# A change to a kernel

A Trainium2 kernel in raw Bass. Each change is traced through the code before it is run; then its result is given, and at the end why.

## The inputs

From the reference program:

~~~python
kernel_name = 'mk_decoder_preln_d1_seqx_r8_33bf95'
~~~

The reference program's inputs, by name, type and shape:

~~~text
x: float32 [16, 56, 256]
ctx_2048: float32 [16, 1500, 256]
L0_attn_W_Q: float32 [16, 256, 128]
L0_attn_W_K: float32 [16, 256, 128]
L0_attn_W_V: float32 [16, 256, 128]
L0_attn_W_O: float32 [16, 128, 256]
L0_attn_b_Q: float32 [16, 128]
L0_attn_b_K: float32 [16, 128]
L0_attn_b_V: float32 [16, 128]
L0_attn_b_O: float32 [256]
L0_xattn_ln_w: float32 [256]
L0_xattn_ln_b: float32 [256]
L0_xattn_wq: float32 [2048, 256]
L0_xattn_wq_scale: float32 []
L0_xattn_q_in_scale: float32 [256]
L0_xattn_wqx: float32 [2048, 256]
L0_xattn_wqx_scale: float32 []
L0_xattn_qx_in_scale: float32 [256]
L0_xattn_wk: float32 [1024, 256]
L0_xattn_wk_scale: float32 []
L0_xattn_k_in_scale: float32 [256]
L0_xattn_wv: float32 [1024, 256]
L0_xattn_wv_scale: float32 []
L0_xattn_v_in_scale: float32 [256]
L0_xattn_w_kv_x: float32 [2048, 256]
L0_xattn_qln_w: float32 [128]
L0_xattn_qln_b: float32 [128]
L0_xattn_kln_w: float32 [128]
L0_xattn_kln_b: float32 [128]
L0_xattn_qxln_w: float32 [128]
L0_xattn_qxln_b: float32 [128]
L0_xattn_kxln_w: float32 [128]
L0_xattn_kxln_b: float32 [128]
L0_xattn_wproj: float32 [256, 4096]
L0_xattn_proj_w_scale: float32 []
L0_xattn_proj_in_scale: float32 []
L0_xattn_proj_smooth: float32 [4096]
L0_ffn_norm_w: float32 [256]
L0_ffn_gate_w: float32 [16, 256]
L0_ffn_gate_b: float32 [16]
L0_ffn_w1: float32 [16, 512, 256]
L0_ffn_b1: float32 [16, 512]
L0_ffn_w2: float32 [16, 256, 256]
L0_ffn_b2: float32 [16, 256]
~~~

## The kernel

This version passes the check below. Parts that the changes do not touch are left out, as marked.

~~~python
from contextlib import ExitStack
import numpy as np
import concourse.bass as bass
from concourse import mybir
F32 = mybir.dt.float32
F32R = mybir.dt.float32r
BF16 = mybir.dt.bfloat16
U16 = mybir.dt.uint16
ALU = mybir.AluOpType
ACT = mybir.ActivationFunctionType
AX_X = mybir.AxisListType.X
B, S, C = 16, 56, 256
SC = 1500
NH, G, D = 16, 8, 128
HPG = NH // G
KC = C // 128
# ... lines 17 to 20 left out
CH = 512
TT_C, NT_C = 125, 12
E, I, TOPK = 16, 256, 4
# ... lines 24 to 28 left out
V_LNW, V_LNB, V_QS, V_KS, V_QXS, V_VS, V_NW = 0, 2, 4, 6, 8, 10, 12
V_QLW, V_QLB, V_KLW, V_KLB, V_QXLW, V_QXLB, V_KXLW, V_KXLB = 14, 15, 16, 17, 18, 19, 20, 21
V_SQ, V_SK, V_SQX, V_SV, V_SPW, V_SPI = 22, 23, 24, 25, 26, 27
# ... lines 32 to 44 left out
        self.sem = nc.alloc_semaphore(name)
# ... lines 46 to 66 left out
def normalise_phase(nc, k, mode):
    with Phase(nc) as ctx:
        ctx.callback(ctx.clear)
        def sb(name, shape, dt=F32):
            return ctx.enter_context(nc.sbuf_tensor(f"{mode}_{name}", shape, dt))
# ... lines 72 to 93 left out
        with nc.Block() as block:
# ... lines 95 to 102 left out
            def _(dve):
                link = Chain(dve, dve_step)
                def norm(r, dst, src, scale_only=False):
# ... lines 106 to 117 left out
                    dve.sem_inc(pow_in.sem, 1)
# ... lines 119 to 128 left out
                if mode == "attn":
                    norm(0, xn, k.x)
                    dve.sem_inc(normed.sem, 1)
# ... lines 132 to 134 left out
                elif mode == "xattn":
                    norm(0, xn, k.x)
                    norm(1, xn, xn)
                    dve.sem_inc(normed.sem, 1)
# ... lines 139 to 148 left out
                else:
                    norm(0, k.xh, k.x)
                    norm(1, xn, k.xh, scale_only=True)
                    dve.sem_inc(normed.sem, 1)
# ... lines 153 to 162 left out
            def _(act):
                for j in range(4):
# ... lines 165 to 170 left out
                    elif mode == "xattn":
                        ins = act.activation(dst, src, ACT.Identity, scale=k.vec[:, V_LNW + c:V_LNW + c + 1],
                                             bias=k.vec[:, V_LNB + c:V_LNB + c + 1])
                    else:
                        ins = act.mul(dst, src, k.vec[:, V_NW + c:V_NW + c + 1])
# ... lines 176 to 189 left out
def attention_phase(nc, k):
    NTC = 4
    NCH = 6
    NST = 2
    with Phase(nc) as ctx:
        ctx.callback(ctx.clear)
        def sb(name, shape, dt=F32):
            return ctx.enter_context(nc.sbuf_tensor(f"a_{name}", shape, dt))
        def bank(name, shape):
            return ctx.enter_context(nc.psum_tensor(f"a_{name}", shape, F32))
        def sig(name, per_unit=1):
            return Signal(nc, ctx, f"a_{name}", 2 * per_unit)
        w_raw = [sb(f"w_raw{j}", [128, KC, CH]) for j in range(NST)]
# ... lines 203 to 211 left out
        v = sb("v", [T2, HH, D])
# ... lines 213 to 224 left out
        w_loaded = [sig(f"w_loaded{j}") for j in range(NST)]
# ... lines 226 to 229 left out
        cosined, cross_done, tok_done = sig("cosined", NTC), sig("cross_done", NTC), sig("tok_done", NTC)
        turned, turned_read = sig("turned", NTC), sig("turned_read", NTC)
# ... lines 232 to 238 left out
        wait, there = pipe.wait, pipe.there
        def first(i, m):
            return isinstance(i, int) and i == 0 and m == 0
        with nc.Block() as block:
            @block.sync
            def _(sp):
                for c in range(2 * NCH):
                    if c >= NST:
                        old = c - NST
                        sp.wait_ge(w_lo_done[old // NCH].sem, old % NCH + 1)
                    sp.dma_start(w_raw[c % NST][:], k.d_attn_w[c // NCH, c % NCH]).then_inc(w_loaded[c % NST].sem, 16)
# ... lines 250 to 252 left out
            def weight_hi(act, c):
                act.wait_ge(w_loaded[c % NST].sem, 16 * (c // NST + 1))
                act.activation(w_hi[:, c], w_raw[c % NST][:], ACT.Copy).then_inc(w_hi_done.sem, 1)
            def weight_lo(eng, c):
                eng.wait_ge(w_hi_done.sem, c + 1)
                eng.tensor_tensor(w_lo[:, c], w_raw[c % NST][:], w_hi[:, c].bitcast(F32),
                                  ALU.subtract).then_inc(w_lo_done[c // NCH].sem, 1)
            @block.scalar
            def _(act):
                for c in range(NCH):
                    weight_hi(act, c)
                def body(i):
# ... lines 265 to 275 left out
                    def unturn(m, c):
# ... lines 277 to 280 left out
                        wait(act, turned, i, NTC * m + c + 1)
# ... lines 282 to 296 left out
                    for m in range(2):
# ... lines 298 to 312 left out
                        if first(i, m):
                            for c in range(NTC, NCH):
# ... lines 315 to 317 left out
            def _(pool):
                def body(i):
                    def cross(m, c):
# ... lines 321 to 323 left out
                        wait(pool, tok_done, i, NTC * m + c - 1)
                        src = biased[c % 2][:].rearrange("p (h e two) -> p h e two", h=4, two=2)
                        dst = crossed[c % 2][:].rearrange("p (h e two) -> p h e two", h=4, two=2)
                        sin = k.sin[:, 0:D // 2].unsqueeze(1).to_broadcast([T2, 4, D // 2])
                        nsin = k.sin[:, D // 2:D].unsqueeze(1).to_broadcast([T2, 4, D // 2])
                        pool.tensor_tensor(dst[:, :, :, 0], src[:, :, :, 1], nsin, ALU.mult)
                        pool.tensor_tensor(dst[:, :, :, 1], src[:, :, :, 0], sin, ALU.mult).then_inc(cross_done.sem, 1)
                        if first(i, m):
                            weight_lo(pool, NCH + c)
                    def weigh(m, s):
# ... lines 334 to 336 left out
                        pool.tensor_tensor(sc[s][:], sc[s][:], sm[:, s, :].unsqueeze(2).to_broadcast([T2, 4, T2]),
                                           ALU.mult).then_inc(weighed.sem, 1)
                    for m in range(2):
                        if m == 0 and there(i, 0):
                            wait(pool, xhi_done, i, 1)
                            pool.tensor_tensor(x_lo[:], k.xT[:, :, bass.ds(i * T2, T2)], x_hi[:].bitcast(F32),
                                               ALU.subtract).then_inc(xlo_done.sem, 1)
# ... lines 344 to 349 left out
                        if first(i, m):
                            for c in range(NTC, NCH):
# ... lines 352 to 354 left out
            def _(dve):
                dve.sem_inc(summed_read.sem, 1)
                for c in range(NCH):
                    weight_lo(dve, c)
                def body(i):
                    def add_bias(m, c, out):
                        wait(dve, projected, i, NCH * m + c + 1)
                        at = R_BQKV + (m * NCH + c) * CH
                        dve.tensor_tensor(out, pj[c % 2][:], k.rows[0:T2, at:at + CH], ALU.add).then_inc(bias_done.sem, 1)
                    def rotate(m, c):
# ... lines 365 to 368 left out
                        wait(dve, turned, i, NTC * m + c - 1)
                        cos = k.cos[:, :].unsqueeze(1).to_broadcast([T2, 4, D])
                        dve.tensor_tensor(tok[c % 2][:].rearrange("p (h e) -> p h e", h=4),
                                          biased[c % 2][:].rearrange("p (h e) -> p h e", h=4), cos,
                                          ALU.mult).then_inc(cosined.sem, 1)
                    def rotated(m, c):
                        if not there(i, m):
                            return
                        wait(dve, cosined, i, NTC * m + c + 1)
                        wait(dve, cross_done, i, NTC * m + c + 1)
                        dve.tensor_tensor(tok[c % 2][:], tok[c % 2][:], crossed[c % 2][:], ALU.add).then_inc(tok_done.sem, 1)
                    def values(m, s):
# ... lines 381 to 383 left out
                        add_bias(m, NTC + s, v[:, 4 * s:4 * s + 4, :].rearrange("p h e -> p (h e)"))
                    def mask(m, s):
# ... lines 386 to 389 left out
                        dve.tensor_tensor(sc[s][:], ps[s][:], k.cmask[:, :].unsqueeze(1).to_broadcast([T2, 4, T2]),
                                          ALU.mult).then_inc(masked.sem, 1)
                        wait(dve, masked, i, 2 * m + s + 1)
                        dve.tensor_reduce(mx[:, s, :], sc[s][:], AX_X, ALU.max,
                                          apply_absolute_value=True).then_inc(maxed.sem, 1)
                    def shift(m, s):
# ... lines 396 to 399 left out
                        dve.tensor_tensor(ab[s][:], ab[s][:], mx[:, s, :].unsqueeze(2).to_broadcast([T2, 4, T2]),
                                          ALU.subtract).then_inc(shifted.sem, 1)
                    def row_sums(m, s):
# ... lines 403 to 406 left out
                        dve.tensor_tensor(sc[s][:], ab[s][:], sg[s][:], ALU.mult).then_inc(sum_step.sem, 1)
                        wait(dve, sum_step, i, n + 1)
                        dve.tensor_reduce(sm[:, s, :], sc[s][:], AX_X, ALU.add,
                                          apply_absolute_value=True).then_inc(sum_step.sem, 1)
                        wait(dve, sum_step, i, n + 2)
                        dve.tensor_scalar(sm[:, s, :], sm[:, s, :], 1e-6, None, ALU.add).then_inc(sum_step.sem, 1)
                        wait(dve, sum_step, i, n + 3)
                        dve.reciprocal(sm[:, s, :], sm[:, s, :]).then_inc(inverted.sem, 1)
                    def add_up(m):
# ... lines 416 to 421 left out
                        dve.tensor_tensor(xp, po[:], xp, ALU.add).then_inc(summed_read.sem, 1)
# ... lines 423 to 442 left out
            def _(pe):
                def body(i):
                    def project(m, c):
                        if not there(i, m):
                            return
                        if isinstance(i, int) and i == 0:
                            pe.wait_ge(w_lo_done[m].sem, c + 1)
                        if m == 0 and c == 0:
                            wait(pe, xlo_done, i, 1)
                        wait(pe, bias_done, i, NCH * m + c - 1)
                        terms = [(x, w, kc) for kc in range(KC) for x, w in ((x_hi, w_hi), (x_hi, w_lo), (x_lo, w_hi))]
                        for n, (x, w, kc) in enumerate(terms):
                            ins = pe.matmul(pj[c % 2][:], x[:, kc, :], w[:, NCH * m + c, kc, :], start=n == 0,
                                            stop=n == len(terms) - 1)
                        ins.then_inc(projected.sem, 1)
                    def turn(m, c):
                        if not there(i, m):
                            return
                        wait(pe, tok_done, i, NTC * m + c + 1)
                        if c < 3:
                            wait(pe, turned_read, i, NTC * m + (c if c else -1))
                        else:
                            wait(pe, turned_read, i, NTC * m)
                            wait(pe, w_turned_read, i, 2 * m)
                        for h in range(4):
                            ins = pe.transpose(tp[c // 3][:, h, :], tok[c % 2][:, h * D:(h + 1) * D], k.ident[0:T2, 0:T2])
                        ins.then_inc(turned.sem, 1)
                    def turn_weights(m, s):
# ... lines 471 to 473 left out
                        if s == 0:
                            wait(pe, turned_read, i, NTC * (m + 1))
# ... lines 476 to 479 left out
                    def mix(m, s):
                        if not there(i, m):
                            return
                        wait(pe, w_turned_read, i, 2 * m + s + 1)
                        wait(pe, bias_done, i, NCH * (m + 1) if s else NCH * m + NTC + 1)
                        wait(pe, mixed_read, i, 2 * m + s)
                        for h in range(4):
                            ins = pe.matmul(pz[:, h, :], v[:, 4 * s + h, :], aT[s][:, h, :], start=True, stop=True)
                        ins.then_inc(mixed.sem, 1)
# ... lines 489 to 498 left out
                    def score(m):
                        if not there(i, m):
                            return
                        wait(pe, turned_read, i, NTC * (m + 1))
# ... lines 503 to 508 left out
                    for m in range(2):
                        if m == 0:
                            score(m - 1)
                        project(m, 0)
                        if m == 1:
                            score(m - 1)
                        project(m, 1)
                        sum_heads(m - 2, 0)
                        turn(m, 0)
                        project(m, 2)
                        project(m, 3)
# ... lines 520 to 522 left out
                        project(m, 4)
                        mix(m - 1, 0)
                        turn_weights(m - 1, 1)
                        turn(m, 2)
                        project(m, 5)
                        turn(m, 3)
                        mix(m - 1, 1)
# ... lines 530 to 532 left out
def xattn_phase(nc, k):
    NTC = 5
    NCH = 6
    NST = 3
    SRC = (0, 0, 1, 2, 2, 3)
    INS = (V_QS, V_QS, V_KS, V_QXS, V_QXS, V_VS)
    OUTS = (V_SQ, V_SQ, V_SK, V_SQX, V_SQX, V_SV)
    LNW = (V_QLW, V_QLW, V_KLW, V_QXLW, V_QXLW)
    with Phase(nc) as ctx:
        ctx.callback(ctx.clear)
        def sb(name, shape, dt=F32):
            return ctx.enter_context(nc.sbuf_tensor(f"b_{name}", shape, dt))
        def bank(name, shape):
            return ctx.enter_context(nc.psum_tensor(f"b_{name}", shape, F32))
        def sig(name, per_unit=1):
# ... lines 548 to 553 stand in the diff
        sq = [sb(f"sq{j}", [T2, CH]) for j in range(2)]
        ss = sb("ss", [T2, 4, 4])
        rs = sb("rs", [T2, 4, 4])
        mhalf = sb("mhalf", [T2, 4])
        tok = [sb(f"tok{j}", [T2, CH]) for j in range(2)]
        qkT = sb("qkT", [128, HH + 4, T2])
# ... lines 560 to 564 left out
        v = sb("v", [T2, 4, D])
# ... lines 566 to 573 left out
        pj = [bank(f"pj{j}", [T2, CH]) for j in range(3)]
        tp = [bank(f"tp{j}", [128, 4, T2]) for j in range(2)]
        ps = [bank(f"ps{j}", [T2, 4, T2]) for j in range(2)]
        pzb = bank("pz", [128, 512])
        pz = pzb[:, 0:4 * T2].rearrange("p (h t) -> p h t", h=4)
        pqb = pzb[0:T2, 4 * T2:4 * T2 + HH].rearrange("p (a g) -> p a g", a=HPG)
# ... lines 580 to 585 stand in the diff
        squared, sq_summed, vared, powed = sig("squared", NTC), sig("sq_summed", NTC), sig("vared", NTC), sig("powed", NTC)
        tok_done, turned, turned_read = sig("tok_done", NTC), sig("turned", NTC), sig("turned_read", NTC)
        qb_made, qb_done, qxs_done = sig("qb_made"), sig("qb_done"), sig("qxs_done")
        qx_hi_done, qx_lo_done, qx_stored = sig("qx_hi_done"), sig("qx_lo_done"), sig("qx_stored", 128)
        scored, masked, maxed, shifted = sig("scored", 2), sig("masked", 2), sig("maxed", 2), sig("shifted", 2)
        exped, row_summed, inverted, weighed = sig("exped", 2), sig("row_summed", 2), sig("inverted", 2), sig("weighed", 2)
# ... lines 592 to 596 left out
        wait, there = pipe.wait, pipe.there
        def first(i, m):
            return isinstance(i, int) and i == 0 and m == 0
        with nc.Block() as block:
            @block.sync
            def _(sp):
                for c in range(2 * NCH):
                    if c >= NST:
                        sp.wait_ge(w_lo_done.sem, c - NST + 1)
                    sp.dma_start(w_raw[c % NST][:], k.d_xattn_w[c // NCH, c % NCH]).then_inc(w_loaded[c % NST].sem, 16)
                def body(i):
                    def store_core(m):
# ... lines 609 to 612 left out
                        sp.sem_inc(dma_begun.sem, 1)
                        sp.dma_start(k.d_core[bass.ds(pair, 1), :, hh * HH:(hh + 1) * HH, :]
                                     .rearrange("a p h s -> p (a h) s"), cq[:]).then_inc(cq_stored.sem, 16)
                    def store_queries(m):
# ... lines 617 to 620 left out
                        sp.sem_inc(dma_begun.sem, 1)
                        wait(sp, qb_done, i, m + 1)
                        sp.sem_inc(dma_begun.sem, 1)
# ... lines 624 to 630 left out
                                             .rearrange("a s g -> (a s) g"),
                                             qb[b2 * S:(b2 + 1) * S, a, :]).then_inc(qx_stored.sem, 16)
                    for m in range(2):
                        store_queries(m - 1)
                        store_core(m - 1)
                pipe.run(sp, body)
# ... lines 637 to 646 stand in the diff
                    def square(m, c):
                        if not there(i, m):
                            return
                        wait(act, projected, i, NCH * m + c + 1)
                        wait(act, sq_summed, i, NTC * m + max(c - 1, 0))
                        act.activation(sq[c % 2][:], pj[c % 3][:], ACT.Square).then_inc(squared.sem, 1)
# ... lines 653 to 657 left out
                    def unturn(m, c):
                        if not there(i, m):
                            return
                        wait(act, turned, i, NTC * m + c + 1)
# ... lines 662 to 666 left out
                        act.activation(dst, tp[TP_OF[c]][:], ACT.Identity, scale=k.vec[:, LNW[c]:LNW[c] + 1],
                                       bias=k.vec[:, LNW[c] + 1:LNW[c] + 2]).then_inc(turned_read.sem, 1)
# ... lines 669 to 681 left out
                    def context_queries(m):
                        if not there(i, m):
                            return
                        wait(act, turned_read, i, NTC * (m + 1))
                        wait(act, qx_lo_done, i, m)
                        act.mul(qxs[:], qxT[:], k.vec[:, V_KXLW:V_KXLW + 1]).then_inc(qxs_done.sem, 1)
# ... lines 688 to 716 left out
            def weight_lo(pool, c):
                pool.wait_ge(w_hi_done.sem, c + 1)
                pool.tensor_tensor(w_lo[:, c], w_raw[c % NST][:], w_hi[:, c].bitcast(F32),
                                   ALU.subtract).then_inc(w_lo_done.sem, 1)
            @block.gpsimd
            def _(pool):
# ... lines 723 to 726 left out
                def body(i):
                    def power(m, c):
                        if not there(i, m):
                            return
                        wait(pool, vared, i, NTC * m + c + 1)
                        pool.tensor_tensor(rs[:, c % 4, :], ss[:, c % 4, :], mhalf[:], ALU.pow).then_inc(powed.sem, 1)
                    def weigh(m, s):
# ... lines 734 to 736 left out
                        pool.tensor_tensor(sc[s][:], sc[s][:], sm[:, s, :].unsqueeze(2).to_broadcast([T2, 4, T2]),
                                           ALU.mult).then_inc(weighed.sem, 1)
                    def queries_lo(m):
# ... lines 740 to 742 left out
                        pool.tensor_tensor(qx_lo[:], qxs[:], qx_hi[:].bitcast(F32), ALU.subtract).then_inc(qx_lo_done.sem, 1)
                    for m in range(2):
# ... lines 745 to 752 left out
                                weight_lo(pool, NCH + c)
                        power(m, 4)
                        queries_lo(m - 1)
                        if first(i, m):
                            for c in range(4, NCH):
# ... lines 758 to 783 stand in the diff
                    def square_sums(m, c):
                        if not there(i, m):
                            return
                        n = NTC * m + c + 1
                        wait(dve, squared, i, n)
                        dve.tensor_reduce(ss[:, c % 4, :], sq[c % 2][:].rearrange("p (h e) -> p h e", h=4),
                                          AX_X, ALU.add).then_inc(sq_summed.sem, 1)
                        wait(dve, sq_summed, i, n)
                        dve.tensor_scalar(ss[:, c % 4, :], ss[:, c % 4, :], 1.0 / D, EPS, ALU.mult,
                                          ALU.add).then_inc(vared.sem, 1)
                    def normalise(m, c):
                        if not there(i, m):
                            return
                        wait(dve, powed, i, NTC * m + c + 1)
                        wait(dve, turned, i, NTC * m + c - 1 if c else NTC * m)
                        dve.tensor_tensor(tok[c % 2][:].rearrange("p (h e) -> p h e", h=4),
                                          pj[c % 3][:].rearrange("p (h e) -> p h e", h=4),
                                          rs[:, c % 4, :].unsqueeze(2).to_broadcast([T2, 4, D]),
                                          ALU.mult).then_inc(tok_done.sem, 1)
                        if first(i, m):
                            centre_weights(dve, NCH + c)
                    def shift(m, s):
# ... lines 806 to 810 left out
                        dve.tensor_tensor(sc[s][:], ps[s][:], k.bmask[:, :].unsqueeze(1).to_broadcast([T2, 4, T2]),
                                          ALU.add).then_inc(masked.sem, 1)
                        wait(dve, masked, i, n)
                        dve.tensor_reduce(mx[:, s, :], sc[s][:], AX_X, ALU.max).then_inc(maxed.sem, 1)
                        wait(dve, maxed, i, n)
                        dve.tensor_tensor(sc[s][:], sc[s][:], mx[:, s, :].unsqueeze(2).to_broadcast([T2, 4, T2]),
                                          ALU.subtract).then_inc(shifted.sem, 1)
                    def row_sums(m, s):
# ... lines 819 to 822 left out
                        dve.tensor_reduce(sm[:, s, :], sc[s][:], AX_X, ALU.add).then_inc(row_summed.sem, 1)
                        wait(dve, row_summed, i, n)
                        dve.reciprocal(sm[:, s, :], sm[:, s, :]).then_inc(inverted.sem, 1)
                    def smooth_output(m, s):
# ... lines 827 to 830 left out
                        smooth = k.rsm[:, h0:h0 + 4].unsqueeze(2).to_broadcast([128, 4, T2])
                        dve.tensor_tensor(y[s][:], pz, smooth, ALU.mult).then_inc(mixed_read.sem, 1)
# ... lines 833 to 845 left out
                    def offsets(m):
                        if not there(i, m):
                            return
                        wait(dve, qb_made, i, m + 1)
                        wait(dve, qx_stored, i, 128 * m)
                        dve.tensor_copy(qb[:], pqb).then_inc(qb_done.sem, 1)
# ... lines 852 to 860 stand in the diff
                        normalise(m, 1)
                        row_sums(m - 1, 1)
                        square_sums(m, 3)
                        normalise(m, 2)
                        square_sums(m, 4)
                        smooth_output(m - 1, 0)
# ... lines 867 to 875 left out
            def _(pe):
                def body(i):
                    def project(m, c):
                        if not there(i, m):
                            return
                        if isinstance(i, int) and i == 0:
                            pe.wait_ge(w_lo_done.sem, NCH * m + c + 1)
                        if m == 0 and c == 0:
                            wait(pe, xq_done, i, 1)
                        if c == 2:
                            wait(pe, v_done, i, m)
                        else:
                            wait(pe, tok_done, i, NTC * m + (c - 2 if c >= 3 else c - 1))
                        for n in range(2 * KC):
                            w = (w_hi, w_lo)[n % 2]
                            ins = pe.matmul(pj[c % 3][:], xq[:, SRC[c], n // 2, :], w[:, NCH * m + c, n // 2, :],
                                            start=n == 0, stop=n == 2 * KC - 1)
                        ins.then_inc(projected.sem, 1)
                    def turn(m, c):
                        if not there(i, m):
                            return
                        wait(pe, tok_done, i, NTC * m + c + 1)
                        if c == 3:
                            wait(pe, turned_read, i, NTC * m - 1)
                            wait(pe, w_turned_read, i, 2 * m)
                        else:
                            wait(pe, turned_read, i, NTC * m + (3 if c == 4 else c))
                        for h in range(4):
                            ins = pe.transpose(tp[TP_OF[c]][:, h, :], tok[c % 2][:, h * D:(h + 1) * D], k.ident[0:T2, 0:T2])
                        ins.then_inc(turned.sem, 1)
                    def turn_weights(m, s):
# ... lines 907 to 909 left out
                        if s == 0:
                            wait(pe, turned_read, i, NTC * m + 4)
# ... lines 912 to 915 left out
                    def mix(m, s):
                        if not there(i, m):
                            return
                        wait(pe, w_turned_read, i, 2 * m + s + 1)
                        wait(pe, v_done, i, m + 1)
                        wait(pe, mixed_read, i, 2 * m + s)
                        wait(pe, qb_done, i, m + 1)
                        for h in range(4):
                            ins = pe.matmul(pz[:, h, :], v[:, (4 * s + h) // HPG, :], aT[s][:, h, :], start=True, stop=True)
                        ins.then_inc(mixed.sem, 1)
                    def score(m):
                        if not there(i, m):
                            return
                        wait(pe, turned_read, i, NTC * m + 3)
# ... lines 930 to 935 left out
                    def offsets(m):
                        if not there(i, m):
                            return
                        wait(pe, turned_read, i, NTC * (m + 1))
                        wait(pe, mixed_read, i, 2 * m)
                        for h in range(HH):
                            ins = pe.matmul(pqb[:, h % HPG, h // HPG:h // HPG + 1], qxT[:, h, :],
                                            k.vec[:, V_KXLB:V_KXLB + 1], start=True, stop=True)
                        ins.then_inc(qb_made.sem, 1)
                    for m in range(2):
# ... lines 946 to 965 stand in the diff
    NS = G
    DT = 2 * TT_C
    ND = SC // DT
    PER = 4 * ND
    PC = 3
    NPC = NT_C // PC
    L_SCORE, L_TURN, L_MIX, L_OUT = 3, 4, 5, 6
    with Phase(nc) as ctx:
        ctx.callback(ctx.clear)
        def sb(name, shape, dt=F32):
            return ctx.enter_context(nc.sbuf_tensor(f"c_{name}", shape, dt))
        def sig(name, per=1):
            return Signal(nc, ctx, f"c_{name}", per)
        wk_hi = sb("wk_hi", [128, KC, G * D], F32R)
        wk_lo = sb("wk_lo", [128, KC, G * D], F32R)
        wv = sb("wv", [128, KC, G * D])
# ... lines 982 to 992 left out
        sq = [sb(f"sq{j}", [TT_C, 4, D]) for j in range(2)]
        kn = [sb(f"kn{j}", [TT_C, 4, D]) for j in range(2)]
# ... lines 995 to 1000 left out
        w_mean = sb("w_mean", [128, KC * G])
# ... lines 1002 to 1012 left out
        p_keys = [ctx.enter_context(nc.psum_tensor(f"c_keys{j}", [128, 4, D], F32)) for j in range(2)]
# ... lines 1014 to 1020 left out
        w_loaded, w_ready, w_hi_done, w_lo_done = sig("w_loaded"), sig("w_ready"), sig("w_hi_done"), sig("w_lo_done")
# ... lines 1022 to 1053 left out
        with nc.Block() as block:
            @block.sync
            def _(sp):
                for t in range(KC):
                    sp.dma_start(k.c_wraw[:, t], k.d_ctx_wk[:, t]).then_inc(w_loaded.sem, 16)
                sp.dma_start(wv[:], k.d_ctx_wv).then_inc(w_loaded.sem, 16)
                def body(b):
                    def load_T(d):
                        wait(sp, cT_lo_done, b, d - 2)
                        sp.sem_inc(dma_begun.sem, 1)
                        sp.dma_start(stageT[d % 3][:], k.d_ctxT[bass.ds(b, 1), :, :, d * DT:(d + 1) * DT]
                                     .rearrange("a k p t -> p (a k) t")).then_inc(stagedT[d % 3].sem, 16)
                    def load_C(p):
                        wait(sp, c_lo_done, b, p - 1)
                        sp.sem_inc(dma_begun.sem, 1)
                        sp.dma_start(stageC[p % 2][:], k.d_ctx[bass.ds(b, 1), :, PC * p:PC * (p + 1), :]
                                     .rearrange("a p j c -> (a p) j c")).then_inc(stagedC[p % 2].sem, 16)
                    def load_q(hf):
                        wait(sp, scored, b, 4 * hf + 4 - NS)
                        sp.sem_inc(dma_begun.sem, 1)
                        wait(sp, biased, b, 4 * hf + 4 - NS)
                        sp.sem_inc(dma_begun.sem, 1)
# ... lines 1076 to 1081 left out
                    def store(hf):
                        wait(sp, cq_done, b, 4 * hf + 4 - NS)
                        sp.sem_inc(dma_begun.sem, 1)
# ... lines 1085 to 1108 left out
            def _(act):
                act.wait_ge(w_ready.sem, 1)
                act.activation(wk_hi[:], k.c_wraw[:], ACT.Copy).then_inc(w_hi_done.sem, 1)
                def body(b):
# ... lines 1113 to 1146 left out
                    def mixture(m):
# ... lines 1148 to 1152 left out
                        act.mul(U[:], p_mix[0:QN, 0:C], rsum[:, m % 4:m % 4 + 1]).then_inc(U_done.sem, 1)
# ... lines 1154 to 1159 left out
                    def smoothed_output(m):
# ... lines 1161 to 1165 left out
                        for a in range(HPG):
                            ins = act.mul(y[:, a, :], out_at[:, a * S:(a + 1) * S], k.rsm[:, NH + n + a:NH + n + a + 1])
# ... lines 1168 to 1201 left out
            def _(pool):
# ... lines 1203 to 1205 left out
                pool.tensor_tensor(wk_lo[:], k.c_wraw[:], wk_hi[:].bitcast(F32), ALU.subtract).then_inc(w_lo_done.sem, 1)
                def body(b):
                    if not keys_in(b):
                        return
                    def split_T(d):
                        wait(pool, cT_hi_done, b, d + 1)
                        at = slice(d * DT, (d + 1) * DT)
                        pool.tensor_tensor(cT_lo[:, :, at], stageT[d % 3][:], cT_hi[:, :, at].bitcast(F32),
                                           ALU.subtract).then_inc(cT_lo_done.sem, 1)
                    def split_C(p):
                        wait(pool, c_hi_done, b, p + 1)
                        at = slice(PC * p, PC * (p + 1))
                        pool.tensor_tensor(c_lo[:, at, :], stageC[p % 2][:], c_hi[:, at, :].bitcast(F32),
                                           ALU.subtract).then_inc(c_lo_done.sem, 1)
# ... lines 1220 to 1241 left out
            def _(dve):
                prep = Chain(dve, prep_step)
                dve.wait_ge(w_loaded.sem, 48)
                heads = k.c_wraw[:].rearrange("p k (h e) -> p (k h) e", h=G)
                prep(dve.tensor_reduce(w_mean[:], heads, AX_X, ALU.add))
                prep(dve.tensor_scalar(w_mean[:], w_mean[:], 1.0 / D, None, ALU.mult))
                dve.tensor_tensor(heads, heads, w_mean[:].unsqueeze(2).to_broadcast([128, KC * G, D]),
                                  ALU.subtract).then_inc(w_ready.sem, 1)
                def body(b):
                    def key_sums(t):
                        wait(dve, squared, b, t + 1)
                        dve.tensor_reduce(ss[:, t % 4, :], sq[t % 2][:], AX_X, ALU.add).then_inc(r_step.sem, 1)
                        wait(dve, r_step, b, t + 1)
                        dve.tensor_scalar(ss[:, t % 4, :], ss[:, t % 4, :], 1.0 / D, EPS, ALU.mult, ALU.add).then_inc(vared.sem, 1)
                    def key_norm(t):
# ... lines 1257 to 1260 left out
                        dve.tensor_tensor(kn[t % 2][:], p_keys[t % 2][0:TT_C],
                                          rs[:, t % 4, :].unsqueeze(2).to_broadcast([TT_C, 4, D]),
                                          ALU.mult).then_inc(kn_done.sem, 1)
                    def key_lo(t):
# ... lines 1265 to 1268 left out
                        dve.tensor_tensor(kT_lo[:, q % 2, :, at], kturned, kT_hi[:, q % 2, :, at].bitcast(F32),
                                          ALU.subtract).then_inc(kT_lo_done.sem, 1)
                    def softmax_bias(m):
# ... lines 1272 to 1279 left out
                        dve.tensor_scalar(mx[:, one], mx[:, one], qb[:, g:g + 1], None, ALU.add).then_inc(b_step.sem, 1)
                        wait(dve, b_step, b, 2 * m + 2)
                        wait(dve, exped, b, m - 1)
                        dve.tensor_scalar(ebias[:, one], qb[:, g:g + 1], mx[:, one], SCALE, ALU.subtract,
                                          ALU.mult).then_inc(biased.sem, 1)
# ... lines 1285 to 1290 left out
                    def weights_lo(m, r):
# ... lines 1292 to 1295 left out
                        dve.tensor_tensor(PT_lo[m % 2][:, at, :], pturned, PT_hi[m % 2][:, at, :].bitcast(F32),
                                          ALU.subtract).then_inc(PT_lo_done.sem, 1)
# ... lines 1298 to 1332 left out
            def _(pe):
                pe.wait_ge(w_lo_done.sem, 1)
                pe.wait_ge(w_loaded.sem, 48)
                def body(b):
                    def keys(t):
# ... lines 1338 to 1341 left out
                        terms = [(x, w, kc) for kc in range(KC)
# ... lines 1343 to 1382 left out
                    def mix(m, r):
                        if not there(b, m):
                            return
                        wait(pe, PT_lo_done, b, 3 * m + r + 1)
                        if r == 0:
                            wait(pe, out_read, b, m)
                        if m == 0:
                            wait(pe, c_lo_done, b, r + 2)
                        for a in range(4):
                            j = 4 * r + a
                            for n, (x, w) in enumerate(((PT_hi, c_hi), (PT_hi, c_lo), (PT_lo, c_hi))):
                                ins = pe.matmul(p_mix[0:QN, 0:C], x[m % 2][:, j, :], w[:, j, :],
                                                start=j == 0 and n == 0, stop=j == NT_C - 1 and n == 2)
                        ins.then_inc(mixed.sem, 1)
# ... lines 1397 to 1432 left out
def project_phase(nc, k):
    CW = 4
    NCH = 2 * NH // CW
    with Phase(nc) as ctx:
        ctx.callback(ctx.clear)
        def sb(name, shape, dt=F32):
            return ctx.enter_context(nc.sbuf_tensor(f"d_{name}", shape, dt))
        def sig(name):
            return Signal(nc, ctx, f"d_{name}").sem
        w_raw = [sb(f"w_raw{j}", [128, CW, C]) for j in range(2)]
# ... lines 1443 to 1448 left out
        w_loaded, cat_loaded = [sig("w_loaded0"), sig("w_loaded1")], [sig("cat_loaded0"), sig("cat_loaded1")]
        w_hi_done, w_lo_done, cast, used = sig("w_hi_done"), sig("w_lo_done"), sig("cast"), sig("used")
        osc_done, summed, added = sig("osc_done"), sig("summed"), sig("added")
        with nc.Block() as block:
            @block.sync
            def _(sp):
                for c in range(NCH):
                    if c >= 2:
                        sp.wait_ge(w_lo_done, c - 1)
                    sp.dma_start(w_raw[c % 2][:], k.d_proj_w[:, CW * c:CW * (c + 1), :]).then_inc(w_loaded[c % 2], 16)
# ... lines 1459 to 1465 left out
            def _(act):
                for c in range(NCH):
                    act.wait_ge(w_loaded[c % 2], 16 * (c // 2 + 1))
                    if c >= 2:
                        act.wait_ge(used, c - 1)
                    act.activation(w_hi[c % 2][:], w_raw[c % 2][:], ACT.Copy).then_inc(w_hi_done, 1)
# ... lines 1472 to 1481 left out
            def _(dve):
                dve.tensor_tensor(osc[:], k.vec[:, V_SPI:V_SPI + 1], k.vec[:, V_SPW:V_SPW + 1], ALU.mult).then_inc(osc_done, 1)
                dve.wait_ge(osc_done, 1)
                for c in range(NCH):
                    dve.wait_ge(w_hi_done, c + 1)
                    dve.tensor_tensor(w_lo[c % 2][:], w_raw[c % 2][:], w_hi[c % 2][:].bitcast(F32),
                                      ALU.subtract).then_inc(w_lo_done, 1)
                for p in range(PAIRS):
                    dve.wait_ge(summed, p + 1)
                    dve.scalar_tensor_tensor(k.x[:, p, :], po[p][:], osc[0:T2, 0:1], k.x[:, p, :], ALU.mult,
                                             ALU.add).then_inc(added, 1)
# ... lines 1493 to 1508 left out
def gate_phase(nc, k):
    with Phase(nc) as ctx:
        ctx.callback(ctx.clear)
        def sb(name, shape, dt=F32):
            return ctx.enter_context(nc.sbuf_tensor(f"g_{name}", shape, dt))
        def sig(name, per=1, primed=0):
            return Signal(nc, ctx, f"g_{name}", per, primed)
# ... lines 1516 to 1534 left out
        with nc.Block() as block:
# ... lines 1536 to 1563 left out
            def _(dve):
# ... lines 1565 to 1584 left out
                dve.sem_inc(exped_in.sem, 1)
# ... lines 1586 to 1589 left out
                dve.tensor_tensor(k.gates[:], lg[:], best[:].unsqueeze(2).to_broadcast(bc), ALU.mult).then_inc(gated.sem, 1)
# ... lines 1591 to 1593 left out
                dve.sem_inc(g_copied.sem, 1)
                dve.wait_ge(biased.sem, 1)
                link(dve.tensor_tensor(k.x[:], pb[:].rearrange("t a b c -> t (a b) c"), k.x[:], ALU.add))
def expert_phase(nc, k):
# ... lines 1598 to 1601 left out
    with Phase(nc) as ctx:
        ctx.callback(ctx.clear)
        def sb(name, shape, dt=F32):
            return ctx.enter_context(nc.sbuf_tensor(f"e_{name}", shape, dt))
        def sig(name, per_unit=1):
            return Signal(nc, ctx, f"e_{name}", UN * per_unit)
# ... lines 1608 to 1623 left out
        py = [ctx.enter_context(nc.psum_tensor(f"e_py{j}", [T2, 2, C], F32)) for j in range(2)]
# ... lines 1625 to 1632 left out
        wait, there = pipe.wait, pipe.there
# ... lines 1634 to 1641 left out
        with nc.Block() as block:
# ... lines 1643 to 1682 left out
            def _(pool):
                def weights_lo(i, m):
                    j = m % 2
                    for n, (raw, hi, lo) in enumerate(((w1, w1_hi, w1_lo), (w2, w2_hi, w2_lo))):
                        wait(pool, w_hi_done, i, NW * m + n + 1)
                        pool.tensor_tensor(lo[j][:], raw[j][:], hi[j][:].bitcast(F32), ALU.subtract).then_inc(w_lo_done.sem, 1)
                weights_lo(0, 0)
                def body(i):
                    for m in range(UN):
                        for t in range(NI):
                            if there(i, m):
                                n = NI * m + t
                                wait(pool, act_hi_done, i, n + 1)
                                pool.tensor_tensor(act_lo[m % 2][:, t, :], act_f[t][:],
                                                   act_hi[m % 2][:, t, :].bitcast(F32), ALU.subtract).then_inc(act_lo_done.sem, 1)
# ... lines 1698 to 1701 left out
            def _(dve):
                dve.wait_ge(x_split.sem, 1)
                dve.tensor_tensor(x_lo[:], k.xT[:], x_hi[:].bitcast(F32), ALU.subtract).then_inc(x_done.sem, 1)
                dve.wait_ge(b_loaded.sem, 16)
                def body(i):
                    def gate_part(m, t):
# ... lines 1708 to 1712 left out
                        dve.tensor_scalar(a[t][:], ph[2 * t][:], bias, 7.0, ALU.add, ALU.min).then_inc(hid_read.sem, 1)
                    def linear_part(m, t):
# ... lines 1715 to 1719 left out
                        dve.tensor_scalar(bb[t][:], ph[2 * t + 1][:], bias, 7.0, ALU.add, ALU.min).then_inc(hid_read.sem, 1)
                        wait(dve, hid_read, i, 2 * n + 2)
                        dve.tensor_scalar(bb[t][:], bb[t][:], -7.0, 1.0, ALU.max, ALU.add).then_inc(clipped.sem, 1)
                        wait(dve, clipped, i, n + 1)
                        dve.tensor_tensor(bb[t][:], bb[t][:], a[t][:], ALU.mult).then_inc(gated.sem, 1)
# ... lines 1725 to 1792 left out
def decoder_layer(nc, d, out):
# ... lines 1794 to 1803 left out
    with ExitStack() as ctx:
        def sb(name, shape, dt=F32):
            return ctx.enter_context(nc.sbuf_tensor(name, shape, dt))
        k.x = sb("x", [T2, PAIRS, C])
        k.ident = sb("ident", [128, 128])
        k.vec = sb("vec", [128, NV])
# ... lines 1810 to 1854 left out
        with ExitStack() as third:
            k.c_wraw = third.enter_context(nc.sbuf_tensor("c_wraw", [128, KC, G * D], F32))
# ... lines 1857 to 1888 left out
def kernel(**inputs):
# ... lines 1890 to 1897 left out
    def heads(w):
# ... lines 1899 to 1907 left out
    vec = np.concatenate(
# ... lines 1909 to 1938 left out
~~~

## The check

Each version is built for the chip and then run in the instruction-level simulator with its race detector on. The run must end, and the outputs must be finite and agree with the reference within bounds. A version can fail by a data race, a semaphore race, a deadlock, NaN or inf, wrong values, a read of memory that it has not written, or a refusal by the build. The simulator fills memory that was never written with NaN and refuses most reads of bytes that still belong to an earlier tile.

## Change 1, to the kernel above

~~~diff
--- before.py
+++ after.py
@@ -548,6 +548,7 @@
             return Signal(nc, ctx, f"b_{name}", 2 * per_unit)
         w_raw = [sb(f"w_raw{j}", [128, KC, CH]) for j in range(NST)]
         w_mean = sb("w_mean", [128, KC * 4])
+        w_scale = sb("w_scale", [128, NCH, KC])
         w_hi = sb("w_hi", [128, 2 * NCH, KC, CH], F32R)
         w_lo = sb("w_lo", [128, 2 * NCH, KC, CH], F32R)
         xq = sb("xq_pair", [128, 4, KC, T2], F32R)
@@ -580,6 +581,7 @@
         TP_OF = (0, 0, 0, 1, 0)
         w_loaded = [sig(f"w_loaded{j}") for j in range(NST)]
         w_scaled, w_summed, w_averaged, w_ready = sig("w_scaled"), sig("w_summed"), sig("w_averaged"), sig("w_ready")
+        scale_done = sig("scale_done")
         w_hi_done, w_lo_done, half_set = sig("w_hi_done"), sig("w_lo_done"), sig("half_set")
         xq_done = Signal(nc, ctx, "b_xq_done")
         projected, v_done = sig("projected", NCH), sig("v_done")
@@ -637,10 +639,19 @@
                 wait(sp, qx_stored, PAIRS, 0)
                 wait(sp, cq_stored, PAIRS, 0)
             def weight_hi(act, c):
-                act.wait_ge(w_ready.sem, c + 1)
+                n = c % NCH
+                if n < NTC:
+                    act.wait_ge(w_ready.sem, c - c // NCH + 1)
+                else:
+                    act.wait_ge(w_loaded[c % NST].sem, 16 * (c // NST + 1))
+                for kc in range(KC):
+                    ins = act.mul(w_raw[c % NST][:, kc], w_raw[c % NST][:, kc], w_scale[:, n, kc:kc + 1])
+                ins.then_inc(w_scaled.sem, 1)
+                act.wait_ge(w_scaled.sem, c + 1)
                 act.activation(w_hi[:, c], w_raw[c % NST][:], ACT.Copy).then_inc(w_hi_done.sem, 1)
             @block.scalar
             def _(act):
+                act.wait_ge(scale_done.sem, 1)
                 for c in range(NCH):
                     weight_hi(act, c)
                 def body(i):
@@ -758,26 +769,25 @@
                                 weight_lo(pool, NCH + c)
                 pipe.run(pool, body)
             def centre_weights(dve, c):
-                n = c % NCH
+                if c % NCH == NTC:
+                    return
+                n = c - c // NCH
                 dve.wait_ge(w_loaded[c % NST].sem, 16 * (c // NST + 1))
-                raw = w_raw[c % NST][:]
-                for kc in range(KC):
-                    ins = dve.tensor_scalar(raw[:, kc], raw[:, kc], k.vec[:, INS[n] + kc:INS[n] + kc + 1],
-                                            k.vec[:, OUTS[n]:OUTS[n] + 1], ALU.mult, ALU.mult)
-                ins.then_inc(w_scaled.sem, 1)
-                dve.wait_ge(w_scaled.sem, c + 1)
-                if n < NTC:
-                    heads = raw.rearrange("p k (h e) -> p (k h) e", h=4)
-                    dve.tensor_reduce(w_mean[:], heads, AX_X, ALU.add).then_inc(w_summed.sem, 1)
-                    dve.wait_ge(w_summed.sem, c + 1 - c // NCH)
-                    dve.tensor_scalar(w_mean[:], w_mean[:], 1.0 / D, None, ALU.mult).then_inc(w_averaged.sem, 1)
-                    dve.wait_ge(w_averaged.sem, c + 1 - c // NCH)
-                    dve.tensor_tensor(heads, heads, w_mean[:].unsqueeze(2).to_broadcast([128, KC * 4, D]),
-                                      ALU.subtract).then_inc(w_ready.sem, 1)
-                else:
-                    dve.sem_inc(w_ready.sem, 1)
+                if n > 0:
+                    dve.wait_ge(w_ready.sem, n)
+                heads = w_raw[c % NST][:].rearrange("p k (h e) -> p (k h) e", h=4)
+                dve.tensor_reduce(w_mean[:], heads, AX_X, ALU.add).then_inc(w_summed.sem, 1)
+                dve.wait_ge(w_summed.sem, n + 1)
+                dve.tensor_scalar(w_mean[:], w_mean[:], 1.0 / D, None, ALU.mult).then_inc(w_averaged.sem, 1)
+                dve.wait_ge(w_averaged.sem, n + 1)
+                dve.tensor_tensor(heads, heads, w_mean[:].unsqueeze(2).to_broadcast([128, KC * 4, D]),
+                                  ALU.subtract).then_inc(w_ready.sem, 1)
             @block.vector
             def _(dve):
+                for n in range(NCH):
+                    ins = dve.tensor_scalar(w_scale[:, n, :], k.vec[:, INS[n]:INS[n] + KC], k.vec[:, OUTS[n]:OUTS[n] + 1],
+                                            None, ALU.mult)
+                ins.then_inc(scale_done.sem, 1)
                 for c in range(NCH):
                     centre_weights(dve, c)
                 def body(i):
@@ -852,9 +862,9 @@
                     for m in range(2):
                         shift(m - 1, 0)
                         square_sums(m, 0)
-                        offsets(m - 1)
                         shift(m - 1, 1)
                         normalise(m, 0)
+                        offsets(m - 1)
                         square_sums(m, 1)
                         row_sums(m - 1, 0)
                         square_sums(m, 2)
@@ -946,20 +956,20 @@
                         project(m, 0)
                         turn(m - 1, 4)
                         project(m, 1)
+                        project(m, 2)
                         offsets(m - 1)
-                        project(m, 2)
                         turn(m, 0)
                         project(m, 3)
                         turn_weights(m - 1, 0)
+                        project(m, 4)
                         turn(m, 1)
-                        project(m, 4)
                         turn_weights(m - 1, 1)
                         turn(m, 2)
                         mix(m - 1, 0)
                         project(m, 5)
                         turn(m, 3)
+                        mix(m - 1, 1)
                         score(m)
-                        mix(m - 1, 1)
                 pipe.run(pe, body)
 def context_phase(nc, k):
     QN = HPG * S
~~~

### Trace

1. The hunks, in order, all in `xattn_phase` (NTC=5, NCH=6, NST=3, KC=2).
- New SBUF tensor `w_scale` [128, 6, 2] fp32, 48 bytes a partition.
- New signal `scale_done`.
- `weight_hi` on ScalarE: waits on `w_ready` or `w_loaded`, multiplies `w_raw[c % 3]` in place by `w_scale`, increments and waits on `w_scaled`, then copies to `w_hi`. ScalarE first waits on `scale_done`.
- `centre_weights` on VectorE: scaling removed, returns at once for c=5 and c=11, index n = c − c//6, new wait on `w_ready`. VectorE fills `w_scale` first.
- VectorE body: `offsets(m - 1)` moves after `normalise(m, 0)`.
- TensorE body: `project(m, 2)` before `offsets(m - 1)`, `project(m, 4)` before `turn(m, 1)`, `mix(m - 1, 1)` before `score(m)`.

2. `w_scale`. Six `tensor_scalar` write `w_scale[:, n, :]` for n=0..5 from `k.vec[:, INS[n]:INS[n]+2]` with an fp32 pointer scalar. The slices are disjoint. Only the last carries `scale_done`; the Trainium skill, "PSUM — Partial Sum Buffer", states that the VectorE and ScalarE queues are strict FIFO. `act.wait_ge(scale_done.sem, 1)` precedes every read. `act.mul` takes a [128,1] SBUF scale, as `act.mul(qxs[:], qxT[:], k.vec[...])` does. Each row of `w_raw` is scaled by one factor per (partition, kc), and the mean runs over e within that row, so centring and scaling commute up to rounding. Growth is 48 bytes; no space sum.

3. `w_ready` counts. Increments now come for c=0..4 (values 1..5) and c=6..10 (n=5..9, values 6..10). ScalarE waits `c - c // NCH + 1`: c=0 → 1, c=4 → 5, c=6 → 6, c=10 → 10. These match. For c=5 the wait is `w_loaded[2] >= 16*(5//3+1)` = 32, the second load into slot 2; for c=11 it is 64, the fourth. The load for c=8 into slot 2 waits `w_lo_done >= 6`, which follows `weight_hi(5)`, so 32 is met only by load 5. `w_scaled` gets one increment per c from ScalarE, waited as c+1. `w_summed`/`w_averaged` waits n+1 equal the old `c + 1 - c // NCH`. The new `w_ready >= n` orders the rewrite of `w_mean` after the previous subtract. Any other waiter on `w_ready` or `w_scaled` would lie in lines that are left out. The chain for slot reuse (load, centre, scale, copy, `weight_lo`, `w_lo_done`, next load) is closed on every edge.

4. `pj` banks under the new TensorE order. `project(m, 2)` writes `pj[2]` after `v_done >= m`; its waits do not change by moving ahead of `offsets`. `project(m, 4)` writes `pj[1]` after `tok_done >= 5m+2`, which is `normalise(m, 1)`, the last reader of `pj[1]`. Does `normalise(m, 1)` need `turn(m, 1)`? It waits `turned >= NTC*m + c - 1` = 5m, which is `turn(m-1, 4)`, issued earlier. It also needs `powed >= 5m+2`, from `project(m, 1)`. VectorE reaches it after `row_sums(m-1, 0)` and `square_sums(m, 2)`, which depend on `score(m-1)` and `project(m, 2)`, both ahead. `turn(m, 1)` waits on the same `tok_done` value, so the swap adds no `tok_done` wait ahead of it.

5. Does delaying `turn(m, 1)` stall anything that `project(m, 4)` needs? `normalise(m, 3)` needs `turned >= 5m+2`, but it comes after `project(m, 4)` and `turn(m, 1)` and nothing on TensorE before them waits on it. No cycle there.

6. `offsets` across the two engines. TensorE `offsets(m-1)` waits `turned_read >= 5m` (ScalarE `unturn(m-1, 4)`) and `mixed_read >= 2(m-1)`. Now `project(m, 2)` stands before it and waits `v_done >= m`; the producer of `v_done` is left out. `project(m-1, 5)` was issued in the previous round, so the copy of `pj[2]` into `v` can proceed unless its engine is blocked on `qb_made`. On VectorE `offsets(m-1)` has moved later, after `normalise(m, 0)`, which needs `project(m, 0)` and `turned >= 5m`, both ahead on TensorE. On ScalarE a wait on `square(m, 2)` needs `project(m, 2)`, which now comes earlier. TensorE `mix(m-1, 0)` waits `qb_done >= m`; VectorE issues `offsets(m-1)` before `normalise(m, 1)`, long before that. For m=0, i=0: `normalise(0, 0)` calls `centre_weights(dve, 6)`, waiting `w_loaded[0] >= 48`, which needs `w_lo_done >= 4`; `offsets(-1)` returns at once there, so the move does not touch that path.

7. Bank `pzb`. `pqb` and `pz` share one bank. TensorE `offsets(m-1)` writes `pqb` after `mixed_read >= 2(m-1)`, the `smooth_output(m-2, 1)` read. VectorE reads `pqb` after `qb_made >= m`; the next TensorE write to that bank is `mix(m-1, 0)`, gated by `qb_done >= m`. The later VectorE position leaves both gates in force. `qb` is rewritten after `qx_stored >= 128(m-1)`, unchanged.

8. `mix(m-1, 1)` before `score(m)`. `mix(m-1, 1)` waits `w_turned_read >= 2(m-1)+2`, `mixed_read >= 2(m-1)+1` (`smooth_output(m-1, 0)`). Does that VectorE step need `score(m)`? It stands after `square_sums(m, 4)`, which needs `project(m, 4)`, and after `normalise(m, 2)`, needing `turned >= 5m+1`; all are earlier on TensorE. `shift(m, 0)`, which needs `score(m)`, belongs to the next round. `score(m)` is only delayed, which cannot remove an order on `ps`. Does the earlier `mix(m-1, 1)` lose an order on `v` or `aT[1]`? It reads after its own waits on `v_done` and `w_turned_read`. The rewrite of `v` after `project(m, 5)` is guarded in lines left out; an earlier read does not weaken a semaphore guard. ScalarE's order is left out; the release of `w_turned_read` for s=1 follows `turn_weights(m-1, 1)`, and `turn(m, 3)`, still ahead, already waits `w_turned_read >= 2m`, the same value.

9. First round, second weight set. `weight_hi(6+c)` on ScalarE now waits `w_ready >= 6+c`, raised in `normalise(0, c)`, the same instruction point as before. For c=11 ScalarE waits directly on the load, needing `w_lo_done >= 9` from GpSimd's `weight_lo(8)`, which follows `weight_hi(8)`. The old code placed that wait on VectorE; it now sits on ScalarE after its own earlier copies, so nothing circles back.

10. Weighing. No printed line gives a fault. The riskiest new access is the in-place `act.mul` on `w_raw` for c=5 and c=11, closed before by `act.wait_ge(w_loaded[c % NST].sem, 16 * (c // NST + 1))` and after by `act.wait_ge(w_scaled.sem, c + 1)`. The residual risks, in order: the single increment covering two multiplies and six `w_scale` writes, a stall through ScalarE's unprinted order, and rounding. The forecast is that the version passes.

Verdict before the run: it passes the check (chance of passing: 80 in 100).

### Result

The version passed the check.

## Why change 1 passed

A near version failed with a semaphore race:

~~~text
SemaphoreRace: Activation (I-1924) waits for semaphore $110 b_w_ready >= 5, which can be met by DVE (I-2386) (incremented it to 5) and also by DVE (I-2388) (incremented it to 6): on hardware the wait may pass after either.
~~~

From that version to this one:

~~~diff
--- before.py
+++ after.py
@@ -641,5 +641,8 @@
             def weight_hi(act, c):
                 n = c % NCH
-                act.wait_ge(w_ready.sem, c + 1)
+                if n < NTC:
+                    act.wait_ge(w_ready.sem, c - c // NCH + 1)
+                else:
+                    act.wait_ge(w_loaded[c % NST].sem, 16 * (c // NST + 1))
                 for kc in range(KC):
                     ins = act.mul(w_raw[c % NST][:, kc], w_raw[c % NST][:, kc], w_scale[:, n, kc:kc + 1])
@@ -767,19 +770,17 @@
                 pipe.run(pool, body)
             def centre_weights(dve, c):
-                n = c % NCH
+                if c % NCH == NTC:
+                    return
+                n = c - c // NCH
                 dve.wait_ge(w_loaded[c % NST].sem, 16 * (c // NST + 1))
-                raw = w_raw[c % NST][:]
-                if n < NTC:
-                    heads = raw.rearrange("p k (h e) -> p (k h) e", h=4)
-                    if c > 0:
-                        dve.wait_ge(w_ready.sem, c)
-                    dve.tensor_reduce(w_mean[:], heads, AX_X, ALU.add).then_inc(w_summed.sem, 1)
-                    dve.wait_ge(w_summed.sem, c + 1 - c // NCH)
-                    dve.tensor_scalar(w_mean[:], w_mean[:], 1.0 / D, None, ALU.mult).then_inc(w_averaged.sem, 1)
-                    dve.wait_ge(w_averaged.sem, c + 1 - c // NCH)
-                    dve.tensor_tensor(heads, heads, w_mean[:].unsqueeze(2).to_broadcast([128, KC * 4, D]),
-                                      ALU.subtract).then_inc(w_ready.sem, 1)
-                else:
-                    dve.sem_inc(w_ready.sem, 1)
+                if n > 0:
+                    dve.wait_ge(w_ready.sem, n)
+                heads = w_raw[c % NST][:].rearrange("p k (h e) -> p (k h) e", h=4)
+                dve.tensor_reduce(w_mean[:], heads, AX_X, ALU.add).then_inc(w_summed.sem, 1)
+                dve.wait_ge(w_summed.sem, n + 1)
+                dve.tensor_scalar(w_mean[:], w_mean[:], 1.0 / D, None, ALU.mult).then_inc(w_averaged.sem, 1)
+                dve.wait_ge(w_averaged.sem, n + 1)
+                dve.tensor_tensor(heads, heads, w_mean[:].unsqueeze(2).to_broadcast([128, KC * 4, D]),
+                                  ALU.subtract).then_inc(w_ready.sem, 1)
             @block.vector
             def _(dve):
~~~

The weakest place is the count on `w_ready`. In this version only the subtract in `centre_weights` increments it, through `.then_inc(w_ready.sem, 1)`: values 1..5 for c=0..4 and 6..10 for c=6..10. `dve.wait_ge(w_ready.sem, n)` puts each subtract after the previous one has completed, so each value has one producer. Chunks 5 and 11 leave at `if c % NCH == NTC: return`, and ScalarE waits on `w_loaded[c % NST]` for 32 and 64.

The near version kept `dve.sem_inc(w_ready.sem, 1)` for c=5, after only the `w_loaded` wait. The message names a wait for 5, which is `weight_hi` at c=4, met by I-2386 or I-2388: by count the c=4 subtract (the fifth increment) and that bare increment (the sixth). The rule behind the message: an increment that a `>=` wait does not count, and that could meet the wait in place of a counted one, must be ordered after the wait or after the increments that the wait counts. The Trainium skill, "PSUM — Partial Sum Buffer", agrees that a semaphore operation on the sequencer waits for dispatch, not completion. The count could reach 5 with slot 1 of `w_raw` still being centred.

The kernel before the change held the same `sem_inc`. There `dve.wait_ge(w_scaled.sem, c + 1)` preceded it, waiting on a VectorE multiply queued behind the c=4 subtract, which likely protected it. The pass covers the simulator only; the chip was not run.

The trace in hindsight. Step 3 decided it: the values 1..5 and 6..10, and the waits 32 and 64, recount correctly. Step 3 did not note that dropping `dve.sem_inc(w_ready.sem, 1)` is what leaves each value one producer, and step 10 left that count out of its risks. Step 3 rested on left-out lines for other waiters, step 6 for the `v_done` producer and VectorE's later order, step 8 for the guard on `v`, steps 8 and 9 for ScalarE's order. The result settles, for the simulator, the three doubts of step 10: the single increments, a stall through ScalarE, and rounding.

To carry over. When a change removes or moves a wait that stands before a bare `sem_inc`, list every increment of that semaphore and check, for each wait, that every increment it does not count is ordered after the wait or after the increments it counts. A `sem_inc` can fire while an earlier instruction carrying `.then_inc` on the same semaphore is still running.
